# A change to a kernel

A Trainium2 kernel in raw Bass. Each change is traced through the code before it is run; then its result is given, and at the end why.

## The inputs

From the reference program:

~~~python
kernel_name = 'mk_recurrent_d2_jaxref_r8_777ed4'
~~~

The reference program's inputs, by name, type and shape:

~~~text
L0_attn_hidden_states: float32 [8, 512, 128]
L0_attn_W_qkv: float32 [2048, 128]
L0_attn_conv_w: float32 [2048, 1, 4]
L0_attn_W_z: float32 [1024, 128]
L0_attn_W_b: float32 [16, 128]
L0_attn_W_a: float32 [16, 128]
L0_attn_dt_bias: float32 [16]
L0_attn_A_log: float32 [16]
L0_attn_norm_weight: float32 [64]
L0_attn_W_out: float32 [128, 1024]
L0_ffn_ln_g: float32 [128]
L0_ffn_ln_b: float32 [128]
L0_ffn_router_w: float32 [128, 8]
L0_ffn_up_W: float32 [8, 128, 512]
L0_ffn_up_b: float32 [8, 512]
L0_ffn_down_W: float32 [8, 512, 128]
L0_ffn_down_b: float32 [8, 128]
L0_ffn_spec0_W: float32 [2, 512, 512]
L0_ffn_spec0_b: float32 [2, 512]
L0_ffn_ln0_g: float32 [2, 512]
L0_ffn_ln0_b: float32 [2, 512]
L0_ffn_spec1a_W: float32 [2, 512, 256]
L0_ffn_spec1a_b: float32 [2, 256]
L0_ffn_spec1b_W: float32 [2, 256, 512]
L0_ffn_spec1b_b: float32 [2, 512]
L0_ffn_ln1_g: float32 [2, 512]
L0_ffn_ln1_b: float32 [2, 512]
L0_ffn_spec2_W: float32 [2, 512, 512]
L0_ffn_spec2_b: float32 [2, 512]
L1_attn_ln1_w: float32 [128]
L1_attn_ln1_b: float32 [128]
L1_attn_ln2_w: float32 [128]
L1_attn_ln2_b: float32 [128]
L1_attn_q_w: float32 [128, 128]
L1_attn_q_b: float32 [128]
L1_attn_k_w: float32 [128, 128]
L1_attn_k_b: float32 [128]
L1_attn_v_w: float32 [128, 128]
L1_attn_v_b: float32 [128]
L1_attn_o_w: float32 [128, 128]
L1_attn_o_b: float32 [128]
L1_attn_in_proj_w: float32 [128, 512]
L1_attn_conv_w: float32 [256, 4]
L1_attn_conv_b: float32 [256]
L1_attn_x_proj_w: float32 [256, 40]
L1_attn_dt_w: float32 [8, 256]
L1_attn_dt_b: float32 [256]
L1_attn_A_log: float32 [256, 16]
L1_attn_D_param: float32 [256]
L1_attn_ssm_out_w: float32 [256, 128]
L1_attn_mix_weight: float32 [128]
L1_attn_ffn_w1: float32 [128, 512]
L1_attn_ffn_b1: float32 [512]
L1_attn_ffn_w2: float32 [512, 128]
L1_attn_ffn_b2: float32 [128]
L1_ffn_centroids: float32 [8, 128]
L1_ffn_ln_g: float32 [128]
L1_ffn_ln_b: float32 [128]
L1_ffn_w1: float32 [8, 128, 512]
L1_ffn_b1: float32 [8, 512]
L1_ffn_w2: float32 [8, 512, 128]
L1_ffn_b2: float32 [8, 128]
~~~

## The kernel

This version passes the check below. Parts that the changes do not touch are left out, as marked.

~~~python
from contextlib import ExitStack
import concourse.bass as bass
import numpy as np
from concourse import mybir
F32 = mybir.dt.float32
I32 = mybir.dt.int32
BF16 = mybir.dt.bfloat16
ALU = mybir.AluOpType
ACT = mybir.ActivationFunctionType
AX = mybir.AxisListType
EXP_LN = "natural_log_exp_and_others"
P = 128
H = 128
S = 512
CH = S // P
NB = 8
NT = NB * CH
NVH, NKH, DK = 16, 8, 64
NG = 4
# ... lines 20 to 24 left out
E = 8
# ... lines 26 to 29 left out
DB = DI // P
# ... lines 31 to 33 left out
REGION = NT * P
TILE = 256
NTILE = 2 * NT * P // TILE + E - 1
# ... lines 37 to 39 left out
MID_ROW = FB * F + FB // 2 * F
N_SMALL = 26
SMALL = FB * H + H
DOWN_ROW = SMALL + N_SMALL
LN_EPS = 1e-5
# ... lines 45 to 47 left out
    def __init__(self, sem, names, rounds=None):
        self.sem, self.names, self.n, self.first = sem, names, 0, None
        if rounds is not None:
            self.first, total = [], 0
            for one in rounds:
                self.first.append((total, one))
                total += len(one)
    def at(self, rnd, name):
        if self.first is None:
            return self.sem, rnd * len(self.names) + self.names.index(name) + 1
        begin, names = self.first[rnd]
        return self.sem, begin + names.index(name) + 1
    def give(self, rnd, name):
        self.n += 1
        assert self.at(rnd, name)[1] == self.n, (name, rnd, self.n)
        return self.sem
class Loads:
    def __init__(self, sem):
        self.sem, self.n = sem, 0
    def up(self):
        self.n += 16
        return self.sem, 16
    def now(self):
        return self.sem, self.n
class Ctx:
    def __init__(self, nc, stack):
        self.nc, self.stack = nc, stack
        self.w = {}
    def sb(self, name, shape, dtype=F32):
        return self.stack.enter_context(self.nc.sbuf_tensor(name, shape, dtype))
    def sem(self, name):
        return self.nc.alloc_semaphore(name=name)
    def steps(self, name, names=None, rounds=None):
        return Steps(self.sem(name), names, rounds)
    def loads(self, name):
        return Loads(self.sem(name))
def in_turn(programs):
    programs = list(programs)
    while programs:
        for p in list(programs):
            if next(p, "end") == "end":
                programs.remove(p)
def fence(C, *signals):
    nc = C.nc
    for engine in (nc.tensor, nc.scalar, nc.vector, nc.gpsimd, nc.sync):
        for sem, value in signals:
            engine.wait_ge(sem, value)
# ... lines 95 to 102 left out
    for name, shape, value in (("ones", [P, P], 1.0), ("eps_ln", [P, 1], LN_EPS), ("minus_half", [P, CH], -0.5), ("eps_rms", [P, 1], DK * RMS_EPS), ("head_ones", [P, P], 0.0),
                               ("mask_wide", [P, P], 0.0), ("head_of", [P, NH1], HD ** -0.5)):
        C.w[name] = C.sb(name, shape)
        pool.memset(C.w[name][:, :], value).then_inc(wave(), 1)
    ones, head_ones, mask_wide, head_of = (C.w[n] for n in ("ones", "head_ones", "mask_wide", "head_of"))
    before = C.w["before"] = C.sb("before", [P, E, E])
# ... lines 109 to 115 left out
    for name, op, base, mult, step in (("ident", ALU.is_equal, 0, 1, -1), ("mask_strict", ALU.is_ge, -1, -1, 1)):
        C.w[name] = C.sb(name, [P, P])
        pool.affine_select(out=C.w[name][:, :], in_=ones[:, :], compare_op=op, fill=0.0, base=base,
                           pattern=[[step, P]], channel_multiplier=mult).then_inc(wave(), 1)
    ident = C.w["ident"]
# ... lines 121 to 132 left out
    for name, src in (("ident16", ident), ("mask_neg", mask_wide)):
        C.w[name] = C.sb(name, [P, P], BF16)
# ... lines 135 to 140 left out
    ident = w["ident"]
# ... lines 142 to 179 left out
def load_weights(C, ins, loads, names_shapes):
    for name, shape in names_shapes:
        C.w[name] = C.sb(name, shape)
        C.nc.sync.dma_start(C.w[name][tuple(slice(None) for _ in shape)], ins[name]).then_inc(*loads.up())
    return loads.now()
# ... lines 185 to 191 left out
        sb = C.sb
        self.x = [sb(f"g_x{i}", [P, CH, H]) for i in range(2)]
        self.xn_tok = sb("g_xn_tok", [P, CH, H])
        self.xn = [sb(f"g_xn{i}", [P, 3 + S]) for i in range(2)]
        self.stats, self.mv, self.rstd = sb("g_stats", [P, CH, 6]), sb("g_mv", [P, CH, 2]), sb("g_rstd", [P, CH])
# ... lines 197 to 202 left out
        self.x_in = [C.loads(f"g_x_in{i}") for i in range(2)]
# ... lines 204 to 214 left out
    def __init__(self, C):
        sb = C.sb
        self.k = [sb(f"ch_k{i}", [P, NG, HALF]) for i in range(2)]
        self.q = [sb(f"ch_q{i}", [P, NG, HALF]) for i in range(2)]
        self.v = [sb(f"ch_v{i}", [P, NP, HALF]) for i in range(2)]
        self.sz = [sb(f"ch_z{i}", [P, NP, HALF]) for i in range(2)]
        self.pe = C.steps("ch_matmuls", self.PE)
        self.act = C.steps("ch_activations", self.ACT)
        self.dve = C.steps("ch_convolved", self.DVE)
# ... lines 224 to 228 left out
    def __init__(self, C, n, banks):
        def sb(name):
            return C.sb(f"s{n}_{name}", [P, NP, C64])
        self.n, self.bank = n, banks
        self.da = self.up2 = sb("da")
        self.do = self.low2 = sb("do")
        self.up = sb("up")
        self.low = sb("low")
        self.pe = C.steps(f"s{n}_matmuls", self.PE)
        self.act = C.steps(f"s{n}_activations", self.ACT)
        self.dve = C.steps(f"s{n}_vectors", self.DVE)
        self.pool = C.steps(f"s{n}_pool", self.POOL)
class Solved:
    def __init__(self, C, i):
        self.z = C.sb(f"sd_z{i}", [P, NP, C64])
        self.at = C.sb(f"sd_at{i}", [P, NP, C64])
        self.kdec = C.sb(f"sd_kdec{i}", [P, NP, C64])
class State:
    def __init__(self, C, banks):
        sb = C.sb
        self.bank = banks
        self.eg = [sb(f"st_eg{i}", [P, NP, C64]) for i in range(3)]
        self.kg = [sb(f"st_kg{i}", [P, NP, C64]) for i in range(2)]
        self.qd = [sb(f"st_qd{i}", [P, NP, C64]) for i in range(2)]
        self.xp = sb("st_xp", [P, NP, C64])
        self.err = sb("st_err", [P, NP, C64])
        self.s = [sb(f"st_s{i}", [P, NP, C64]) for i in range(2)]
        self.scd = sb("st_scd", [P, NP, C64])
        self.h = [sb(f"st_h{i}", [P, NP, P]) for i in range(3)]
        self.eg_in = [C.loads(f"st_eg_in{i}") for i in range(3)]
        last = NCHUNK - 1
        self.pe = C.steps("st_matmuls", rounds=[["x", "tx"] + (["su"] if m % NCHUNK < last else []) + ["o"] for m in range(NM)])
        self.act = C.steps("st_activations", ["err"])
        self.dve = C.steps("st_vectors", ["xp", "s", "h"])
        self.pool = C.steps("st_pool", rounds=[["kg", "qd"] + (["scd"] if m % NCHUNK < last else []) for m in range(NM)])
        self.zeroed = C.steps("st_zeroed", ["s"])
class Output:
    def __init__(self, C):
        self.sq = C.sb("out_sq", [P, NP // 2, P])
        self.rstd = [C.sb(f"out_rstd{i}", [P, NP // 2, P]) for i in range(2)]
        self.pe = C.steps("out_matmuls", ["n0", "n1", "o"])
        self.act = C.steps("out_activations", ["ln0", "rs0", "ln1", "rs1"])
        self.dve = C.steps("out_copies", ["s0"])
        self.pool = C.steps("out_pool", ["sq0", "sq1", "hn0", "hn1"])
class Emitted:
    def __init__(self, banks):
        self.banks, self.taken = banks, 0
        self.free = [None] * len(banks)
        self.gates, self.half, self.solved, self.chained, self.blocks = -1, -1, [-1, -1], -1, -1
        self.centered, self.routed = False, -1
# ... lines 279 to 291 left out
    ident = w["ident"]
# ... lines 293 to 296 left out
        go.free[n] = signal
# ... lines 298 to 302 left out
        xn = G.xn[b % 2]
# ... lines 304 to 346 left out
        go.half = hf
# ... lines 348 to 423 left out
        go.half = hf
# ... lines 425 to 504 left out
        go.half = hf
# ... lines 506 to 558 left out
        go.half = hf
# ... lines 560 to 584 left out
        go.half = hf
# ... lines 586 to 592 left out
    ident = w["ident"]
    for r in range(NM // 2):
        m = 2 * r + T.n
        b, c, i, t0, s0 = chunk_of(m)
# ... lines 597 to 681 left out
        go.solved[T.n] = r
# ... lines 683 to 721 left out
        go.solved[T.n] = r
# ... lines 723 to 728 left out
        b, c, i, t0, s0 = chunk_of(m)
# ... lines 730 to 744 left out
        dve.tensor_tensor(by_key(T.up), keys(bx[:, 0:256]), by_key(T.da), ALU.mult).then_inc(T.dve.give(r, "up"), 1)
# ... lines 746 to 748 left out
        dve.tensor_tensor(by_key(d.at), keys(bx[:, 256:512]), by_key(T.do), ALU.mult).then_inc(T.dve.give(r, "at"), 1)
# ... lines 750 to 771 left out
        go.solved[T.n] = r
# ... lines 773 to 785 left out
        for _ in range(7):
            yield
        go.solved[T.n] = r
# ... lines 789 to 793 left out
        b, c, i, t0, s0 = chunk_of(m)
# ... lines 795 to 837 left out
        go.chained = m
# ... lines 839 to 848 left out
        go.chained = m
# ... lines 850 to 857 left out
        b, c, i, t0, s0 = chunk_of(m)
# ... lines 859 to 880 left out
        go.chained = m
# ... lines 882 to 885 left out
        b, c, i, t0, s0 = chunk_of(m)
# ... lines 887 to 911 left out
        go.chained = m
# ... lines 913 to 933 left out
        go.chained = m
# ... lines 935 to 945 left out
        go.free[n] = signal
# ... lines 947 to 957 left out
        bank = into(O.dve.at(n, "s0"))
# ... lines 959 to 962 left out
        go.blocks = n
# ... lines 964 to 982 left out
        go.blocks = n
# ... lines 984 to 994 left out
        bank = go.banks[go.take()]
# ... lines 996 to 999 left out
        dve.tensor_copy(C.s0[:, n, :], bank[:, 0:P]).then_inc(O.dve.give(n, "s0"), 1)
        go.blocks = n
# ... lines 1002 to 1031 left out
        go.blocks = n
        yield
class Routed:
    def __init__(self, C):
        sb = C.sb
        self.weight = sb("r_weight", [P, 2, NT])
        self.slot = sb("r_slot", [P, 2, NT], I32)
        self.source_i, self.target_i = sb("r_source_i", [P, NTILE, 2], I32), sb("r_target_i", [P, NTILE, 2], I32)
        self.table_i = sb("r_table_i", [P, NTILE], I32)
        self.plan = C.steps("r_plan", ["count", "over", "tiles", "ends", "starts", "tix0", "tix16", "tix32", "ge", "expert", "cap", "hot", "hs", "first", "hc", "filled",
                                       "tile", "local", "l0", "l1", "region", "lim", "min", "max", "source", "target", "table", "si", "ti", "wi"])
# ... lines 1043 to 1048 left out
        def sb(name, shape, dtype=F32):
            return C.sb(f"m_{name}", shape, dtype)
        self.xn_dram = xn_dram
        self.rs = sb("rs", [P, CH])
        self.logit = sb("logit", [P, CH, E])
        self.order, self.at = sb("order", [P, CH, E]), sb("at", [P, CH])
# ... lines 1055 to 1062 left out
        def on(buf, at, n, m=1):
# ... lines 1064 to 1082 left out
        for _ in range(6):
            yield
        go.routed = b
# ... lines 1086 to 1092 left out
        go.free[n] = signal
# ... lines 1094 to 1103 left out
        bank = into(M.dve.at(b, "raw"))
# ... lines 1105 to 1108 left out
        for _ in range(4):
            yield
        bank = into(M.dve.at(b, "pos"))
# ... lines 1112 to 1116 left out
        go.routed = b
# ... lines 1118 to 1130 left out
        for _ in range(4):
# ... lines 1132 to 1135 left out
        go.routed = b
# ... lines 1137 to 1144 left out
        blocks = slice(b * CH, (b + 1) * CH)
# ... lines 1146 to 1160 left out
        bank = go.banks[go.take()]
        dve.tensor_tensor(M.rs[:, :], G.rstd[:, :], G.rstd[:, :], ALU.mult).then_inc(sig("sq"), 1)
        dve.wait_ge(*was("sq"))
        dve.tensor_tensor(M.rs[:, :], M.rs[:, :], G.mv[:, :, 1], ALU.mult).then_inc(sig("var"), 1)
# ... lines 1165 to 1167 left out
        rs = M.rs[:, :].unsqueeze(2)
# ... lines 1169 to 1195 left out
        bank = go.banks[go.take()]
# ... lines 1197 to 1209 left out
        dve.tensor_reduce(M.slot_f[:, :, :], M.mine[:, :, :].rearrange("p k (c e) -> p k c e", c=CH), AX.X, ALU.add).then_inc(sig("slot"), 1)
# ... lines 1211 to 1216 left out
        go.routed = b
# ... lines 1218 to 1233 left out
        for _ in range(4):
# ... lines 1235 to 1246 left out
        go.routed = b
# ... lines 1248 to 1328 left out
    def __init__(self, C):
        self.rows = C.s0[:, NT // 2:NT, :].rearrange("p c h -> p (c h)")
        self.sums = C.sb("ce_sums", [P, FB])
        self.small = C.sb("ce_small", [P, E, N_SMALL])
        self.load, self.store = C.loads("ce_load"), C.loads("ce_store")
        self.copied = C.loads("ce_copied")
        self.zeros, self.zeroed, self.cleared = C.sb("ce_zeros", [P, 2 * H]), C.loads("ce_zeroed"), C.loads("ce_cleared")
        self.dve = C.steps("ce_vectors", self.DVE)
# ... lines 1337 to 1391 left out
    loaded = 0
# ... lines 1393 to 1411 left out
    go.centered = True
def layer0_delta(C, R, ins, gate_dram, made, t_mid, t_down, routed, answered, xn_dram):
    nc, w = C.nc, C.w
    loaded = load_weights(C, ins, C.loads("weights0"), [
# ... lines 1416 to 1420 left out
    G, X, V, O = Gates(C, gate_dram), Channels(C), State(C, C.bank[4:6]), Output(C)
    T = [Solve(C, n, C.bank[2 * n:2 * n + 2]) for n in range(2)]
    D = [Solved(C, i) for i in range(3)]
    Z = Centered(C)
# ... lines 1425 to 1446 left out
    go = Emitted(shared)
    in_turn([state_sp(C, G, V, go), solved_marks(T[0], go), solved_marks(T[1], go), project_sp(C, G, X, V, T, go, ins), output_marks(go),
             centered_sp(C, Z, ins, t_mid, t_down, go), router_sp(C, G, M, go)])
    go = Emitted(shared)
    in_turn([state_pool(C, G, X, V, go), *(solve_pool(C, G, X, V, D, t, go) for t in T), project_pool(C, G, X, V, T, go), output_pool(C, V, O, go),
             router_pool(C, R, G, M, Z, go, routed)])
    go = Emitted(shared)
    in_turn([state_pe(C, G, X, V, D, T, O, go), *(solve_pe(C, G, X, D, t, go) for t in T), project_pe(C, G, X, V, T, go), output_pe(C, V, O, go),
             router_pe(C, R, G, M, go)])
    go = Emitted(shared)
    in_turn([state_act(C, V, go), *(solve_act(C, G, X, V, D, t, go) for t in T), project_act(C, G, X, V, T, go), output_act(C, V, O, go),
             tables_act(C, Z, ins, t_mid, t_down, routed, answered), router_act(C, R, G, M, go)])
    go = Emitted(shared)
# ... lines 1460 to 1468 left out
        for _ in range(8):
            yield
        go.solved[T.n] = r
# ... lines 1472 to 1476 left out
        for _ in range(4):
            yield
        go.blocks = n
        yield
class TileLine:
# ... lines 1482 to 1484 left out
    def __init__(self, C, n, banks):
        def sb(name, shape):
            return C.sb(f"e{n}_{name}", shape)
        self.n, self.a, self.b = n, banks[0], banks[1]
        self.up_w, self.mid_w, self.down_w = sb("up_w", [P, UP_ROW]), sb("mid_w", [P, MID_ROW]), sb("down_w", [P, DOWN_ROW])
        self.x = sb("x", [P, 2, H])
        self.n_chan = sb("n_chan", [P, TILE])
        self.h1, self.pre, self.sq, self.hid = (sb(name, [P, FB, TILE]) for name in ("h1", "pre", "sq", "hid"))
        self.t1 = sb("t1", [P, 2, TILE])
        self.rstd = sb("rstd", [P, TILE])
        self.out = sb("out", [P, 2, H])
        self.up_in, self.mid_in, self.down_in, self.x_in, self.put = (C.loads(f"e{n}_{name}") for name in ("up_in", "mid_in", "down_in", "x_in", "put"))
        self.tr = C.steps(f"e{n}_transposes", ["tr"])
        self.pe = C.steps(f"e{n}_matmuls", self.PE)
        self.act = C.steps(f"e{n}_activations", self.ACT)
        self.dve = C.steps(f"e{n}_vectors", self.DVE)
# ... lines 1501 to 1506 left out
PRE_B, MID_B, GELU_G, GELU_B, NORM_G, NORM_B, TAKE, ROOT, GELU, PLAIN = 0, 4, 6, 10, 14, 18, 22, 23, 24, 25
# ... lines 1508 to 1510 left out
        for X in lines:
# ... lines 1512 to 1518 left out
        for X, i, stage in tiles_of(k, lines):
# ... lines 1520 to 1566 left out
def tiles_act(C, lines):
    act, w = C.nc.scalar, C.w
    for k in TURNS:
        for X, i, stage in tiles_of(k, lines):
# ... lines 1571 to 1588 left out
            elif stage == 4:
# ... lines 1590 to 1595 left out
                for m in range(FB):
                    act.activation(X.sq[:, m, :], X.pre[:, m, :], ACT.Gelu, bias=X.small(GELU_B + m),
                                   scale=X.small(GELU_G + m)).then_inc(X.act.give(i, f"g{m}"), 1)
            elif stage == 5 and i + 1 < PER_LINE:
                act.wait_ge(*X.tr.at(i + 1, "tr"))
                act.activation(X.n_chan[:, :], X.a[:, 0:TILE], ACT.Identity, bias=w["f_ln_b"][:, 0:1],
                               scale=w["f_ln_g"][:, 0:1]).then_inc(X.act.give(i + 1, "nc"), 1)
def tiles_dve(C, lines):
    dve = C.nc.vector
    def keep(X, i, m):
        bank = X.a if m < 2 else X.b
        dve.tensor_scalar(X.pre[:, m, :], bank[:, m % 2 * TILE:(m % 2 + 1) * TILE], X.small(TAKE), X.small(PRE_B + m),
                          ALU.mult, ALU.add).then_inc(X.dve.give(i, f"a{m}"), 1)
    for k in TURNS:
# ... lines 1610 to 1628 left out
        for X, i, stage in turn:
# ... lines 1630 to 1633 left out
            elif stage == 3:
                for m, made in enumerate(("ba", "bb")):
# ... lines 1636 to 1638 left out
                    pre = X.pre[:, 2 * m:2 * m + 2, :].rearrange("p m t -> p (m t)")
# ... lines 1640 to 1650 left out
def tiles_pool(C, R, lines, tables, routed, answered):
    pool = C.nc.gpsimd
    t_up, t_mid, t_down = tables
    def at(index):
        return bass.IndirectOffsetOnAxis(ap=index, axis=0)
    def weights(X, i, dst, table, loads):
        t = X.n + NLINE * i
        pool.indirect_dma_start(out=dst[:, :], out_offset=None, in_=table, in_offset=at(R.table_i[:, t:t + 1])).then_inc(*loads.up())
    def rows(X, i):
        t = X.n + NLINE * i
        for c in range(2):
            pool.indirect_dma_start(out=X.x[:, c, :], out_offset=None, in_=routed, in_offset=at(R.source_i[:, t, c:c + 1])).then_inc(*X.x_in.up())
# ... lines 1663 to 1667 left out
    for k in TURNS:
        for X, i, stage in tiles_of(k, lines):
            more = i + 1 < PER_LINE
            if stage == 0 and more:
                pool.wait_ge(*X.act.at(i, "h3"))
                weights(X, i + 1, X.up_w, t_up, X.up_in)
            elif stage == 3 and more:
                pool.wait_ge(*X.pe.at(i, "bb"))
                weights(X, i + 1, X.mid_w, t_mid, X.mid_in)
            elif stage == 5:
                if i + 2 < PER_LINE:
                    pool.wait_ge(*X.tr.at(i + 1, "tr"))
                    rows(X, i + 2)
                if i >= 0:
                    t = X.n + NLINE * i
                    pool.wait_ge(*X.dve.at(i, "out"))
                    for c in range(2):
                        pool.indirect_dma_start(out=answered, out_offset=at(R.target_i[:, t, c:c + 1]),
# ... lines 1686 to 1744 stand in the diff
    tiles_pool(C, R, X, tables, routed, answered)
    for x in X:
        nc.gpsimd.wait_ge(*x.put.now())
# ... lines 1748 to 1757 stand in the diff
        self.xn1 = C.sb("xn1", [P, NT, H])
        self.s1 = C.s0
        self.xhat_chan = flat2(self.s1[:, :, :])
        self.slot_i = C.sb("slot_i", [P, NT], I32)
        self.scores = C.sb("scores", [P, E, NT])
def layer1_weights(C, ins):
# ... lines 1764 to 1771 stand in the diff
    for name in ("v_b", "o_b", "mix", "ffn_b2"):
        w[name] = C.sb(name, [P, H])
        nc.sync.dma_start(w[name][:, :], ins[name].partition_broadcast(P)).then_inc(*loads.up())
    w["neg_a1"] = C.sb("neg_a1", [P, DB, DS])
    act, dve = nc.scalar, nc.vector
    ready = C.steps("prep1", ["a", "m", "neg", "add", "inv", "ow", "ob", "rest", "slot", "skip0", "skip1", "ssm"])
# ... lines 1778 to 1780 left out
    act.activation(w["mix"][:, :], w["mix"][:, :], ACT.Exp, scale=-1.0).then_inc(ready.give(0, "m"), 1)
# ... lines 1782 to 1788 left out
    dve.tensor_tensor(w["o_w"][:, :], w["o_w"][:, :], w["mix"][:, :], ALU.mult).then_inc(ready.give(0, "ow"), 1)
# ... lines 1790 to 1794 left out
    dve.tensor_reduce(w["slot_of"][:, :], w["head_of"][:, :].rearrange("p (r s) -> p s r", s=4), AX.X, ALU.add).then_inc(ready.give(0, "slot"), 1)
    w["skip"] = C.sb("skip", [P, DB, P])
    for m in range(DB):
        dve.tensor_scalar(w["skip"][:, m, :], w["ident"][:, :], w["d_param"][:, m:m + 1], None, ALU.mult).then_inc(ready.give(0, f"skip{m}"), 1)
    dve.tensor_tensor(w["ssm_out_w"][:, :, :], w["ssm_out_w"][:, :, :], w["mix"][:, :].unsqueeze(1).to_broadcast([P, DB, H]),
                      ALU.mult).then_inc(ready.give(0, "ssm"), 1)
    return loads.now(), ready.at(0, "ssm")
def rsqrt(C, rstd, mv, steps, r, added, name):
    pool = C.nc.gpsimd
# ... lines 1804 to 1865 stand in the diff
    return ([("scores", s) for s in range(0, 4, slots_at_once(i))] + [("maxima", 0)]
            + [("weights", kt) for kt in range(i + 1)] + [("values", i)])
class Attention:
    def __init__(self, C):
        sb = C.sb
# ... lines 1871 to 1912 left out
class Stage1:
    def __init__(self):
        self.projected, self.attended, self.scanned = -1, -1, -1
        self.free = None
        self.units = 1
def units(line, go):
    while True:
        for _ in range(go.units):
            if next(line, "end") == "end":
                return
        yield
def attention_pe(C, A, Z, T, go):
# ... lines 1925 to 1961 left out
    for b in range(NB):
# ... lines 1963 to 2017 left out
            end(b * CH + CH - 1, n)
            yield
        go.attended = b
        if b + 1 < NB:
# ... lines 2022 to 2028 stand in the diff
        if b >= 2:
            act.wait_ge(*Z.pe.at(b - 2, "z1"))
            act.wait_ge(*A.in_pe.at(b - 2, "v"))
        act.activation(A.x_chan[b % 2][:, :], R.xhat_chan[:, b * S:(b + 1) * S], ACT.Identity, scale=w["pre_w"][:, 0:1],
                       bias=w["pre_b"][:, 0:1]).then_inc(A.in_act.give(b, "x"), 1)
# ... lines 2034 to 2037 left out
        act.activation(A.q[:, :], C.bank[0][:, :], ACT.Identity, bias=w["q_b"][:, 0:1]).then_inc(A.in_act.give(b, "q"), 1)
# ... lines 2039 to 2041 left out
        act.activation(A.k[b % 2][:, :], C.bank[1][:, :], ACT.Identity, bias=w["k_b"][:, 0:1]).then_inc(A.in_act.give(b, "k"), 1)
# ... lines 2043 to 2045 left out
    def end(t, n):
        b, i = t // CH, t % CH
        if n == 0:
            act.wait_ge(*A.pe.at(t, f"o{i}"))
            if t:
                act.wait_ge(*A.end_pe.at(t - 1, "tr"))
            act.activation(A.o_raw[:, :], obank[:, :], ACT.Copy).then_inc(A.end_act.give(t, "raw"), 1)
        elif n == 2:
# ... lines 2054 to 2056 left out
            act.activation(A.o_chan[b % 2][:, i * P:(i + 1) * P], obank[:, 0:P], ACT.Copy).then_inc(A.end_act.give(t, "oc"), 1)
# ... lines 2058 to 2177 left out
class StateSpace:
    CONV = sum([[f"c{m}{j}" for j in (3, 2, 1, 0)] for m in range(DB)], [])
    N_ROWS, N_H = 3, 3
    def __init__(self, C):
# ... lines 2182 to 2268 left out
def state_space_act(C, A, Z, T, go):
    act, w = C.nc.scalar, C.w
    b5, b6 = C.bank[5], C.bank[6]
    for b in range(NB):
# ... lines 2273 to 2309 left out
        def decays(n):
# ... lines 2311 to 2314 left out
            for m in range(DB):
                act.activation(Z.da[n % 2][:, m, m:], Z.dt[:, m, m:], ACT.Exp,
                               scale=w["neg_a1"][:, m, n:n + 1]).then_inc(Z.act.give(b, f"a{n}_{m}"), 1)
# ... lines 2318 to 2326 left out
def state_space_dve(C, A, Z, T, go):
    dve, w = C.nc.vector, C.w
    for b in range(NB):
# ... lines 2330 to 2356 left out
        def drive(n):
            rows, loaded = Z.rows_of(b, n)
# ... lines 2359 to 2369 left out
        for n in range(DS):
# ... lines 2371 to 2376 left out
            rows, _ = Z.rows_of(b, n)
            dve.wait_ge(*was(f"s{n}"))
            dve.tensor_tensor(h[:, :, :], rows[:, 1, :].unsqueeze(1).to_broadcast([P, DB, S]), h[:, :, :], ALU.mult).then_inc(sig(f"m{n}"), 1)
# ... lines 2380 to 2388 left out
def state_space_pool(C, Z, go):
# ... lines 2390 to 2393 left out
    for b in range(NB):
        while go.projected < b:
            yield
        for _ in range(7 + 2 * DS):
            yield
# ... lines 2399 to 2407 stand in the diff
        self.act = C.steps("tl_activations", ["nc", "h0", "h1", "h2", "h3"])
        self.pool = C.steps("tl_powers", ["va", "rs"])
        self.dve = C.steps("tl_vectors", ["x2", "ob", *LN4, "n0", "n1", "n2", "n3", "fb", "end"])
def tail_pe(C, A, Z, T, go):
    pe, w, bank = C.nc.tensor, C.w, C.bank[7]
    for b in range(NB):
# ... lines 2414 to 2436 left out
        t.then_inc(T.pe.give(b, "tr"), 1)
# ... lines 2438 to 2455 left out
def tail_act(C, A, Z, T, go):
    act, w, bank = C.nc.scalar, C.w, C.bank[7]
    for b in range(NB):
        while min(go.attended, go.scanned) < b:
            yield
        yield
        yield
        yield
        act.wait_ge(*T.pe.at(b, "tr"))
        act.activation(T.n_chan[:, :], bank[:, :], ACT.Identity, bias=w["mid_b"][:, 0:1], scale=w["mid_w"][:, 0:1]).then_inc(T.act.give(b, "nc"), 1)
        yield
        for m in range(FB):
            act.wait_ge(*T.pe.at(b, f"u{m}"))
            if m == 0 and b:
                act.wait_ge(*T.pe.at(b - 1, "dn"))
            act.activation(T.hid[:, m, :], bank[:, :], ACT.Gelu, bias=w["ffn_b1"][:, m:m + 1]).then_inc(T.act.give(b, f"h{m}"), 1)
            yield
        yield
        yield
# ... lines 2475 to 2521 left out
class Selection:
# ... lines 2523 to 2525 left out
    def __init__(self, C):
# ... lines 2527 to 2585 left out
def selection_dve(C, R, G, go):
    dve, w, bank = C.nc.vector, C.w, C.bank[7]
    cap, scores = NB * S // E, R.scores
# ... lines 2589 to 2603 left out
    for x in range(E - 1):
# ... lines 2605 to 2650 left out
        dve.tensor_copy(G.total[:, :], G.excl[:, 0, NT:NT + 1]).then_inc(sig("sum"), 1)
# ... lines 2652 to 2661 left out
        dve.tensor_tensor(G.avail[:, :], G.avail[:, :], G.picks[:, x, :], ALU.subtract).then_inc(sig("avail"), 1)
# ... lines 2663 to 2676 left out
    dve.tensor_tensor(G.pos[:, :, :], G.pos[:, :, :], G.picks[:, :, :], ALU.mult).then_inc(last.give(0, "mine"), 1)
    dve.wait_ge(*last.at(0, "mine"))
    dve.tensor_reduce(G.slot_f[:, :], G.pos[:, :, :].rearrange("p e t -> p t e"), AX.X, ALU.add).then_inc(last.give(0, "slot"), 1)
    dve.wait_ge(*last.at(0, "slot"))
    dve.tensor_copy(R.slot_i[:, :], G.slot_f[:, :]).then_inc(last.give(0, "done"), 1)
# ... lines 2682 to 2705 stand in the diff
    in_turn([attention_dve(C, A, Z, T, go), units(state_space_dve(C, A, Z, T, go), go), tail_dve(C, R, A, Z, T, go), selection_dve(C, R, G, go)])
    fence(C, T.dve.at(NB - 1, "end"), T.act.at(NB - 1, "h3"), G.last.at(0, "done"), Z.dve.at(NB - 1, "f"), A.end_act.at(NB * CH - 1, "oc"))
class Expert1:
    def __init__(self, C, n, banks):
        self.bank, self.n = banks, n
        self.tok = C.sb(f"x{n}_tok", [P, CH, H])
        self.n_tok = C.sb(f"x{n}_n_tok", [P, CH, H])
        self.n_chan = C.sb(f"x{n}_n_chan", [P, S])
        self.hid = C.sb(f"x{n}_hid", [P, FB, S])
        self.out = C.sb(f"x{n}_out", [P, CH, H])
        self.stats, self.mv, self.rstd = C.sb(f"x{n}_stats", [P, CH, 6]), C.sb(f"x{n}_mv", [P, CH, 2]), C.sb(f"x{n}_rstd", [P, CH])
        self.load, self.store = C.loads(f"x{n}_load"), C.loads(f"x{n}_store")
        self.pe = C.steps(f"x{n}_matmuls", ["tr", "u0", "u1", "u2", "u3", "dn"])
        self.act = C.steps(f"x{n}_activations", ["nc", "h0", "h1", "h2", "h3"])
        self.pool = C.steps(f"x{n}_powers", ["va", "rs"])
        self.dve = C.steps(f"x{n}_vectors", [*LN4, "n0", "n1", "n2", "n3", "out"])
def expert1_sp(C, X, routed, answered, scattered):
    sp = C.nc.sync
    for r, x in enumerate(range(X.n, E, 2)):
# ... lines 2725 to 2728 left out
        sp.dma_start(X.tok[:, :, :], routed[x * S:(x + 1) * S, :].rearrange("(c p) h -> p c h", p=P)).then_inc(*X.load.up())
# ... lines 2730 to 2732 left out
        sp.dma_start(answered[x * S:(x + 1) * S, :].rearrange("(c p) h -> p c h", p=P), X.out[:, :, :]).then_inc(*X.store.up())
# ... lines 2734 to 2805 left out
def layer1_experts(C, R, ins, outs, routed, answered):
# ... lines 2807 to 2811 left out
    loaded = loads.now()
# ... lines 2813 to 2825 left out
    for n in range(NT):
        nc.gpsimd.indirect_dma_start(out=hg[:, n, :], out_offset=None, in_=answered,
                                     in_offset=bass.IndirectOffsetOnAxis(ap=R.slot_i[:, n:n + 1], axis=0)).then_inc(*gather.up())
# ... lines 2829 to 2834 left out
    for b in range(NB):
# ... lines 2836 to 2838 left out
        dve.wait_ge(*summed.at(b, "mul"))
        dve.tensor_tensor(rows(C.x_tok, b), rows(C.x_tok, b), rows(R.s1, b), ALU.add).then_inc(summed.give(b, "out"), 1)
    for b in range(NB):
        act.wait_ge(*summed.at(b, "in"))
        act.activation(rows(hg, b), rows(hg, b), ACT.Silu).then_inc(gated.give(b, "silu"), 1)
    for b in range(NB):
        nc.sync.wait_ge(*summed.at(b, "out"))
        nc.sync.dma_start(outs["out"][b].rearrange("(c p) h -> p c h", p=P), C.x_tok[:, b * CH:(b + 1) * CH, :]).then_inc(*stored.up())
    fence(C, stored.now(), gated.at(NB - 1, "silu"))
def build(nc, ins, outs):
    with ExitStack() as whole:
# ... lines 2850 to 2855 left out
        routed = nc.dram_tensor("routed", [NT * P, H], F32).ap()
        answered = nc.dram_tensor("answered", [NT * P, H], F32).ap()
        t_mid = nc.dram_tensor("table_mid", [E * P, MID_ROW], F32).ap()
        t_down = nc.dram_tensor("table_down", [E * P, DOWN_ROW], F32).ap()
        routed0 = nc.dram_tensor("routed0", [E * REGION, H], F32).ap()
        answered0 = nc.dram_tensor("answered0", [(E - 1) * REGION + (NTILE + 1) * TILE, H], F32).ap()
        bc_dram = nc.dram_tensor("bc_scratch", [NB, 2, DS, S], F32).ap()
        C.s0 = C.sb("s0", [P, NT, H])
        xn_dram = nc.dram_tensor("xn_scratch", [NB, S, H], F32).ap()
        w = C.w
        w["f_ln_g"], w["f_ln_b"] = C.sb("f_ln_g", [P, 1]), C.sb("f_ln_b", [P, 1])
        routing = Routed(C)
        with ExitStack() as C.stack:
# ... lines 2869 to 2882 stand in the diff
                layer1_experts(C, R, ins, outs, routed, answered)
def host_layout(x):
    a = {}
    heads = np.array(SLOT_HEADS)
    def three(rows):
        out = np.zeros((96, rows.shape[1]), rows.dtype)
# ... lines 2889 to 2962 left out
def kernel(**inputs):
# ... lines 2964 to 2968 left out
    ins = {k[3:]: nc.dram_tensor(k, v.shape, F32, kind="ExternalInput").ap() for k, v in arrays.items()}
# ... lines 2970 to 2972 left out
~~~

## The check

Each version is built for the chip and then run in the instruction-level simulator with its race detector on. The run must end, and the outputs must be finite and agree with the reference within bounds. A version can fail by a data race, a semaphore race, a deadlock, NaN or inf, wrong values, a read of memory that it has not written, or a refusal by the build. The simulator fills memory that was never written with NaN and refuses most reads of bytes that still belong to an earlier tile.

## Change 1, to the kernel above

~~~diff
--- before.py
+++ after.py
@@ -1686,59 +1686,134 @@
                                                 in_=X.out[:, c, :], in_offset=None).then_inc(*X.put.up())
                     if more:
                         weights(X, i + 1, X.down_w, t_down, X.down_in)
-class Sums:
-    def __init__(self, C, n, X, xn):
-        self.n, self.xn = n, xn
-        self.rows = X.h1[:, :, :].rearrange("p m t -> p (m t)").rearrange("p (k h) -> p k h", h=H)
-        self.acc = X.hid[:, 0:2, :].rearrange("p m t -> p (m t)").rearrange("p (c h) -> p c h", h=H)
-        self.got = C.loads(f"y{n}_got")
-        self.dve = C.steps(f"y{n}_sums", [f"a{c}" for c in range(CH)] + [f"b{c}" for c in range(CH)] + ["mul", "out"])
-        self.act = C.steps(f"y{n}_silu", ["silu"])
-def sums_pool(C, R, Y, answered):
-    pool = C.nc.gpsimd
-    for r, b in enumerate(range(Y.n, NB, 2)):
-        if r:
-            pool.wait_ge(*Y.dve.at(r - 1, f"b{CH - 1}"))
+class Between:
+    def __init__(self, C, X, xn):
+        self.xn = xn
+        self.rows = [x.h1[:, :, :].rearrange("p m t -> p (m t)").rearrange("p (k h) -> p k h", h=H) for x in X[:2]]
+        self.acc = [x.hid[:, 0:2, :].rearrange("p m t -> p (m t)").rearrange("p (c h) -> p c h", h=H) for x in X[:2]]
+        self.n_tok = [x.pre[:, 0:2, :].rearrange("p m t -> p (m t)").rearrange("p (c h) -> p c h", h=H) for x in X[:2]]
+        self.n_chan = [x.pre[:, 2:4, :].rearrange("p m t -> p (m t)") for x in X[:2]]
+        self.stats, self.mv, self.var, self.rstd = ([C.sb(f"y{n}_{name}", shape) for n in range(2)] for name, shape in (
+            ("stats", [P, CH, 6]), ("mv", [P, CH, 2]), ("var", [P, 2, CH]), ("rstd", [P, 2, CH])))
+        self.got = [C.loads(f"y{n}_got") for n in range(2)]
+        apply = sum([[f"x{c}", f"n{c}"] for c in range(CH)], [])
+        self.dve = C.steps("y_vectors", rounds=[
+            ([f"a{c}" for c in range(CH)] + [f"b{c}" for c in range(CH)] if b < NB else []) + (apply if 0 < b <= NB else [])
+            + (["mul", "out"] + sum([[f"s{c}", f"v{c}"] for c in range(CH)], []) if b < NB else []) + (["sc"] if b >= 2 else [])
+            for b in range(NB + 2)])
+        self.act = C.steps("y_activations", rounds=[(["silu"] if b < NB else []) + (["xh", "nc"] if b else []) for b in range(NB + 1)])
+        self.pool = C.steps("y_powers", ["v0", "v1", "rs"])
+        self.pe = C.steps("y_matmuls", rounds=[(["tr"] if b < NB else []) + (["ct"] if b else []) for b in range(NB + 1)])
+def between_pool(C, R, Y, answered):
+    pool, w = C.nc.gpsimd, C.w
+    def gathers(b):
+        if b >= 2:
+            pool.wait_ge(*Y.dve.at(b - 2, f"b{CH - 1}"))
         for k in range(2):
             for c in range(CH):
                 t = b * CH + c
-                pool.indirect_dma_start(out=Y.rows[:, k * CH + c, :], out_offset=None, in_=answered,
-                                        in_offset=bass.IndirectOffsetOnAxis(ap=R.slot[:, k, t:t + 1], axis=0)).then_inc(*Y.got.up())
-        yield
-def sums_act(C, Y):
-    act = C.nc.scalar
-    for r, b in enumerate(range(Y.n, NB, 2)):
-        act.wait_ge(*Y.dve.at(r, f"b{CH - 1}"))
-        act.activation(Y.acc[:, :, :], Y.acc[:, :, :], ACT.Silu).then_inc(Y.act.give(r, "silu"), 1)
-        yield
-def sums_dve(C, R, Y):
+                pool.indirect_dma_start(out=Y.rows[b % 2][:, k * CH + c, :], out_offset=None, in_=answered,
+                                        in_offset=bass.IndirectOffsetOnAxis(ap=R.slot[:, k, t:t + 1], axis=0)).then_inc(*Y.got[b % 2].up())
+    gathers(0)
+    gathers(1)
+    for b in range(NB):
+        var, v = Y.var[b % 2], Y.mv[b % 2][:, :, 1]
+        pool.wait_ge(*Y.dve.at(b, f"v{CH - 1}"))
+        if b >= 2:
+            pool.wait_ge(*Y.dve.at(b - 1, f"n{CH - 1}"))
+        pool.tensor_scalar(var[:, 0, :], v, LN_EPS, None, ALU.add).then_inc(Y.pool.give(b, "v0"), 1)
+        pool.tensor_scalar(var[:, 1, :], v, 1.0 + LN_EPS, LN_EPS * LN_EPS, ALU.mult, ALU.add).then_inc(Y.pool.give(b, "v1"), 1)
+        pool.wait_ge(*Y.pool.at(b, "v1"))
+        pool.tensor_tensor(Y.rstd[b % 2][:, :, :], var[:, :, :], w["minus_half"][:, :].unsqueeze(1).to_broadcast([P, 2, CH]),
+                           ALU.pow).then_inc(Y.pool.give(b, "rs"), 1)
+        if b + 2 < NB:
+            gathers(b + 2)
+def between_act(C, L, Y, loaded):
+    act, w = C.nc.scalar, C.w
+    act.wait_ge(*loaded)
+    for b in range(NB + 1):
+        if b < NB:
+            act.wait_ge(*Y.dve.at(b, f"b{CH - 1}"))
+            act.activation(Y.acc[b % 2][:, :, :], Y.acc[b % 2][:, :, :], ACT.Silu).then_inc(Y.act.give(b, "silu"), 1)
+        if b:
+            bank = C.bank[6 + (b - 1) % 2]
+            act.wait_ge(*Y.pe.at(b - 1, "tr"))
+            act.activation(L.xhat_chan[:, (b - 1) * S:b * S], bank[:, :], ACT.Copy).then_inc(Y.act.give(b, "xh"), 1)
+            if b >= 3:
+                act.wait_ge(*Y.pe.at(b - 2, "ct"))
+            act.activation(Y.n_chan[(b - 1) % 2], bank[:, :], ACT.Identity, scale=w["m_ln_g"][:, 0:1],
+                           bias=w["m_ln_b"][:, 0:1]).then_inc(Y.act.give(b, "nc"), 1)
+def between_pe(C, Y, loaded):
+    pe, w = C.nc.tensor, C.w
+    pe.wait_ge(*loaded)
+    for b in range(NB + 1):
+        if b < NB:
+            pe.wait_ge(*Y.dve.at(b + 1, f"n{CH - 1}"))
+            if b >= 2:
+                pe.wait_ge(*Y.dve.at(b, "sc"))
+            for c in range(CH):
+                t = pe.transpose(C.bank[6 + b % 2][:, c * P:(c + 1) * P], Y.n_tok[b % 2][:, c, :], w["ident"][:, :])
+            t.then_inc(Y.pe.give(b, "tr"), 1)
+        if b:
+            pe.wait_ge(*Y.act.at(b, "nc"))
+            for c in range(CH):
+                t = pe.matmul(C.bank[6 + (b - 1) % 2][:, c * E:(c + 1) * E], Y.n_chan[(b - 1) % 2][:, c * P:(c + 1) * P], w["centroids"][:, :],
+                              start=True, stop=True)
+            t.then_inc(Y.pe.give(b, "ct"), 1)
+def between_dve(C, R, L, Y):
     dve = C.nc.vector
-    for r, b in enumerate(range(Y.n, NB, 2)):
+    for b in range(NB + 2):
         blocks = slice(b * CH, (b + 1) * CH)
-        dve.wait_ge(Y.got.sem, 16 * 2 * CH * (r + 1))
-        if r:
-            dve.wait_ge(*Y.dve.at(r - 1, "out"))
-        for c in range(CH):
-            t = b * CH + c
-            dve.scalar_tensor_tensor(out=Y.acc[:, c, :], in0=Y.rows[:, c, :], scalar=R.weight[:, 0, t:t + 1], in1=Y.xn[:, t, :],
-                                     op0=ALU.mult, op1=ALU.add).then_inc(Y.dve.give(r, f"a{c}"), 1)
-        for c in range(CH):
-            t = b * CH + c
-            dve.wait_ge(*Y.dve.at(r, f"a{c}"))
-            dve.scalar_tensor_tensor(out=Y.acc[:, c, :], in0=Y.rows[:, CH + c, :], scalar=R.weight[:, 1, t:t + 1], in1=Y.acc[:, c, :],
-                                     op0=ALU.mult, op1=ALU.add).then_inc(Y.dve.give(r, f"b{c}"), 1)
-        yield
-        dve.wait_ge(*Y.act.at(r, "silu"))
-        dve.tensor_tensor(Y.acc[:, :, :], Y.acc[:, :, :], C.s0[:, blocks, :], ALU.mult).then_inc(Y.dve.give(r, "mul"), 1)
-        dve.wait_ge(*Y.dve.at(r, "mul"))
-        dve.tensor_tensor(C.x_tok[:, blocks, :], C.x_tok[:, blocks, :], Y.acc[:, :, :], ALU.add).then_inc(Y.dve.give(r, "out"), 1)
-def layer0_mixture(C, R, x_in, tables, routed, answered, xn_dram):
+        if b < NB:
+            rows, acc = Y.rows[b % 2], Y.acc[b % 2]
+            dve.wait_ge(Y.got[b % 2].sem, 16 * 2 * CH * (b // 2 + 1))
+            if b >= 2:
+                dve.wait_ge(*Y.dve.at(b - 2, "out"))
+            for c in range(CH):
+                t = b * CH + c
+                dve.scalar_tensor_tensor(out=acc[:, c, :], in0=rows[:, c, :], scalar=R.weight[:, 0, t:t + 1], in1=Y.xn[:, t, :],
+                                         op0=ALU.mult, op1=ALU.add).then_inc(Y.dve.give(b, f"a{c}"), 1)
+            for c in range(CH):
+                t = b * CH + c
+                dve.wait_ge(*Y.dve.at(b, f"a{c}"))
+                dve.scalar_tensor_tensor(out=acc[:, c, :], in0=rows[:, CH + c, :], scalar=R.weight[:, 1, t:t + 1], in1=acc[:, c, :],
+                                         op0=ALU.mult, op1=ALU.add).then_inc(Y.dve.give(b, f"b{c}"), 1)
+        if 0 < b <= NB:
+            n = (b - 1) % 2
+            dve.wait_ge(*Y.pool.at(b - 1, "rs"))
+            if b >= 3:
+                dve.wait_ge(*Y.pe.at(b - 3, "tr"))
+            for c in range(CH):
+                t = (b - 1) * CH + c
+                dve.tensor_scalar(L.xn1[:, t, :], C.x_tok[:, t, :], Y.mv[n][:, c, 0:1], Y.rstd[n][:, 0, c:c + 1],
+                                  ALU.subtract, ALU.mult).then_inc(Y.dve.give(b, f"x{c}"), 1)
+                dve.tensor_scalar(Y.n_tok[n][:, c, :], C.x_tok[:, t, :], Y.mv[n][:, c, 0:1], Y.rstd[n][:, 1, c:c + 1],
+                                  ALU.subtract, ALU.mult).then_inc(Y.dve.give(b, f"n{c}"), 1)
+        if b < NB:
+            stats, mv = Y.stats[b % 2], Y.mv[b % 2]
+            dve.wait_ge(*Y.act.at(b, "silu"))
+            dve.tensor_tensor(acc, acc, C.s0[:, blocks, :], ALU.mult).then_inc(Y.dve.give(b, "mul"), 1)
+            dve.wait_ge(*Y.dve.at(b, "mul"))
+            dve.tensor_tensor(C.x_tok[:, blocks, :], C.x_tok[:, blocks, :], acc, ALU.add).then_inc(Y.dve.give(b, "out"), 1)
+            dve.wait_ge(*Y.dve.at(b, "out"))
+            for c in range(CH):
+                t = b * CH + c
+                dve.bn_stats(stats[:, c, :], C.x_tok[:, t, :]).then_inc(Y.dve.give(b, f"s{c}"), 1)
+                dve.wait_ge(*Y.dve.at(b, f"s{c}"))
+                dve.bn_aggr(mv[:, c, :], stats[:, c, :]).then_inc(Y.dve.give(b, f"v{c}"), 1)
+        if b >= 2:
+            dve.wait_ge(*Y.pe.at(b - 1, "ct"))
+            dve.tensor_copy(L.scores[:, :, (b - 2) * CH:(b - 1) * CH],
+                            C.bank[6 + b % 2][:, 0:CH * E].rearrange("p (c e) -> p e c", c=CH)).then_inc(Y.dve.give(b, "sc"), 1)
+def layer0_mixture(C, R, L, ins, x_in, tables, routed, answered, xn_dram):
     nc, w = C.nc, C.w
     X = [TileLine(C, n, C.bank[2 * n:2 * n + 2]) for n in range(NLINE)]
     xn = C.sb("r_xn", [P, NT, H])
     xn_in = C.loads("xn_in")
     nc.scalar.dma_start(xn[:, :, :], xn_dram.rearrange("b (c p) h -> p (b c) h", p=P)).then_inc(*xn_in.up())
-    Y = [Sums(C, n, X[n], xn) for n in range(2)]
+    Y = Between(C, X, xn)
+    norm_w = C.loads("norm_weights")
+    load_weights(C, ins, norm_w, [("m_ln_g", [P, 1]), ("m_ln_b", [P, 1]), ("centroids", [P, E])])
     tiles_pe(C, X)
     tiles_act(C, X)
     tiles_dve(C, X)
@@ -1748,10 +1823,11 @@
     nc.vector.wait_ge(*xn_in.now())
     for loads in x_in:
         nc.vector.wait_ge(*loads.now())
-    in_turn([sums_pool(C, R, y, answered) for y in Y])
-    in_turn([sums_act(C, y) for y in Y])
-    in_turn([sums_dve(C, R, y) for y in Y])
-    fence(C, *(y.dve.at(NB // 2 - 1, "out") for y in Y))
+    between_pool(C, R, Y, answered)
+    between_act(C, L, Y, norm_w.now())
+    between_pe(C, Y, norm_w.now())
+    between_dve(C, R, L, Y)
+    fence(C, Y.dve.at(NB + 1, "sc"), Y.act.at(NB, "nc"))
 LN4 = sum([[f"s{c}", f"a{c}"] for c in range(CH)], [])
 class Layer1:
     def __init__(self, C):
@@ -1764,8 +1840,8 @@
     nc, w = C.nc, C.w
     loads = C.loads("weights1")
     load_weights(C, ins, loads, [
-        *[(name, [P, 1]) for name in ("pre_w", "pre_b", "mid_w", "mid_b", "m_ln_g", "m_ln_b", "q_b", "k_b")],
-        ("centroids", [P, E]), ("q_w", [P, H]), ("k_w", [P, H]), ("v_w", [P, H]), ("o_w", [P, H]), ("ssm_out_w", [P, DB, H]),
+        *[(name, [P, 1]) for name in ("pre_w", "pre_b", "mid_w", "mid_b", "q_b", "k_b")],
+        ("q_w", [P, H]), ("k_w", [P, H]), ("v_w", [P, H]), ("o_w", [P, H]), ("ssm_out_w", [P, DB, H]),
         ("in_proj_w", [P, 2 * DI]), ("conv1", [P, DB, 4]), ("conv1_b", [P, DB]), ("dt_in_w", [P, DB, DTR]), ("bc_w", [P, DB, 2 * DS]),
         ("dt_w", [DTR, DI]), ("dt_b", [P, DB]), ("a_log1", [P, DB, DS]), ("d_param", [P, DB]), ("ffn_w1", [P, FF]), ("ffn_b1", [P, FB]),
         ("ffn_w2", [P, FB, H])])
@@ -1804,62 +1880,6 @@
     pool.tensor_scalar(rstd[:, :], mv[:, :, 1], LN_EPS, None, ALU.add).then_inc(steps.give(r, added), 1)
     pool.wait_ge(*steps.at(r, added))
     pool.tensor_tensor(rstd[:, :], rstd[:, :], C.w["minus_half"][:, :], ALU.pow).then_inc(steps.give(r, name), 1)
-class Norms1:
-    def __init__(self, C):
-        self.stats, self.mv, self.rstd = C.sb("n1_stats", [P, CH, 6]), C.sb("n1_mv", [P, CH, 2]), C.sb("n1_rstd", [P, CH])
-        self.n_tok, self.n_chan = C.sb("n1_tok", [P, CH, H]), C.sb("n1_chan", [P, S])
-        self.pe = C.steps("n1_matmuls", ["tr", "ct"])
-        self.act = C.steps("n1_activations", ["xh"])
-        self.dve = C.steps("n1_vectors", [f"x{n}" for n in LN4] + [f"xn{c}" for c in range(CH)]
-                           + [f"y{n}" for n in LN4] + [f"yn{c}" for c in range(CH)] + ["nc", "sc"])
-        self.pool = C.steps("n1_powers", ["va1", "rs1", "va2", "rs2"])
-def norms1_pe(C, R, N):
-    pe, w = C.nc.tensor, C.w
-    for b in range(NB):
-        bank = C.bank[b % 2]
-        if b >= 2:
-            pe.wait_ge(*N.dve.at(b - 2, "sc"))
-        for c in range(CH):
-            pe.wait_ge(*N.dve.at(b, f"yn{c}"))
-            t = pe.transpose(bank[:, c * P:(c + 1) * P], N.n_tok[:, c, :], w["ident"][:, :])
-        t.then_inc(N.pe.give(b, "tr"), 1)
-        pe.wait_ge(*N.dve.at(b, "nc"))
-        for c in range(CH):
-            t = pe.matmul(bank[:, c * E:(c + 1) * E], N.n_chan[:, c * P:(c + 1) * P], w["centroids"][:, :], start=True, stop=True)
-        t.then_inc(N.pe.give(b, "ct"), 1)
-def norms1_act(C, R, N):
-    act, w = C.nc.scalar, C.w
-    for b in range(NB):
-        act.wait_ge(*N.pe.at(b, "tr"))
-        act.activation(R.xhat_chan[:, b * S:(b + 1) * S], C.bank[b % 2][:, :], ACT.Copy).then_inc(N.act.give(b, "xh"), 1)
-def norms1_pool(C, N):
-    pool = C.nc.gpsimd
-    for b in range(NB):
-        for va, rs, t in (("va1", "rs1", "x"), ("va2", "rs2", "y")):
-            pool.wait_ge(*N.dve.at(b, f"{t}a{CH - 1}"))
-            rsqrt(C, N.rstd, N.mv, N.pool, b, va, rs)
-def norms1_dve(C, R, N):
-    dve, w = C.nc.vector, C.w
-    for b in range(NB):
-        rows = slice(b * CH, (b + 1) * CH)
-        for src, dst, t, rs in ((C.x_tok[:, rows, :], R.xn1[:, rows, :], "x", "rs1"), (R.xn1[:, rows, :], N.n_tok, "y", "rs2")):
-            for c in range(CH):
-                if t == "y":
-                    dve.wait_ge(*N.dve.at(b, f"xn{c}"))
-                dve.bn_stats(N.stats[:, c, :], src[:, c, :]).then_inc(N.dve.give(b, f"{t}s{c}"), 1)
-                dve.wait_ge(*N.dve.at(b, f"{t}s{c}"))
-                dve.bn_aggr(N.mv[:, c, :], N.stats[:, c, :]).then_inc(N.dve.give(b, f"{t}a{c}"), 1)
-            dve.wait_ge(*N.pool.at(b, rs))
-            for c in range(CH):
-                dve.tensor_scalar(dst[:, c, :], src[:, c, :], N.mv[:, c, 0:1], N.rstd[:, c:c + 1],
-                                  ALU.subtract, ALU.mult).then_inc(N.dve.give(b, f"{t}n{c}"), 1)
-        dve.wait_ge(*N.act.at(b, "xh"))
-        if b:
-            dve.wait_ge(*N.pe.at(b - 1, "ct"))
-        dve.tensor_scalar(N.n_chan[:, :], R.xhat_chan[:, b * S:(b + 1) * S], w["m_ln_g"][:, 0:1], w["m_ln_b"][:, 0:1],
-                          ALU.mult, ALU.add).then_inc(N.dve.give(b, "nc"), 1)
-        dve.wait_ge(*N.pe.at(b, "ct"))
-        dve.tensor_copy(R.scores[:, :, rows], C.bank[b % 2][:, 0:CH * E].rearrange("p (c e) -> p e c", c=CH)).then_inc(N.dve.give(b, "sc"), 1)
 def slots_at_once(i):
     return (4, 2, 1, 1)[i]
 def attention_turns(i):
@@ -2022,7 +2042,7 @@
             while go.scanned < b - 1:
                 yield
             yield from inputs(b + 1)
-def attention_act(C, R, A, Z, T, go, normed):
+def attention_act(C, R, A, Z, T, go):
     act, w = C.nc.scalar, C.w
     obank = C.bank[4]
     def inputs(b):
@@ -2399,9 +2419,10 @@
         go.scanned = b
         yield
 class Tail:
-    def __init__(self, C, N):
+    def __init__(self, C):
         self.x2 = C.sb("tl_x2", [P, CH, H])
-        self.n_tok, self.n_chan = N.n_tok, N.n_chan
+        self.n_tok = C.sb("tl_n_tok", [P, CH, H])
+        self.n_chan = C.sb("tl_n_chan", [P, S])
         self.hid = C.sb("tl_hid", [P, FB, S])
         self.stats, self.mv, self.rstd = C.sb("tl_stats", [P, CH, 6]), C.sb("tl_mv", [P, CH, 2]), C.sb("tl_rstd", [P, CH])
         self.pe = C.steps("tl_matmuls", ["mo", "mx", "tr", "u0", "u1", "u2", "u3", "dn"])
@@ -2682,24 +2703,15 @@
 def layer1_block(C, R, ins, bc_dram):
     nc = C.nc
     loaded, prepared = layer1_weights(C, ins)
-    N, A, Z, G = Norms1(C), Attention(C), StateSpace(C), Selection(C)
-    T = Tail(C, N)
+    A, Z, T, G = Attention(C), StateSpace(C), Tail(C), Selection(C)
     for engine in (nc.tensor, nc.scalar, nc.vector, nc.gpsimd):
         engine.wait_ge(*loaded)
         engine.wait_ge(*prepared)
-    norms1_pe(C, R, N)
-    norms1_act(C, R, N)
-    norms1_dve(C, R, N)
-    norms1_pool(C, N)
-    normed = N.dve.at(NB - 1, "sc")
-    nc.tensor.wait_ge(*normed)
-    nc.scalar.wait_ge(*normed)
-    nc.vector.wait_ge(*normed)
     state_space_sp(C, Z, bc_dram)
     go = Stage1()
     in_turn([attention_pe(C, A, Z, T, go), units(state_space_pe(C, A, Z, go), go), tail_pe(C, A, Z, T, go), selection_pe(C, G, go)])
     go = Stage1()
-    in_turn([attention_act(C, R, A, Z, T, go, normed), units(state_space_act(C, A, Z, T, go), go), tail_act(C, A, Z, T, go)])
+    in_turn([attention_act(C, R, A, Z, T, go), units(state_space_act(C, A, Z, T, go), go), tail_act(C, A, Z, T, go)])
     go = Stage1()
     in_turn([attention_pool(C, A, Z, T, go), units(state_space_pool(C, Z, go), go), tail_pool(C, T, go), selection_pool(C, G, go)])
     go = Stage1()
@@ -2869,14 +2881,14 @@
             layer0_delta(C, routing, ins, gate_dram, made, t_mid, t_down, routed0, answered0, xn_dram)
         C.stack = whole
         C.x_tok = C.sb("x_tok", [P, NT, H])
+        R = Layer1(C)
         x_in = [C.loads(f"x_in{b}") for b in range(NB)]
         for b in range(NB):
             nc.scalar.dma_start(C.x_tok[:, b * CH:(b + 1) * CH, :], ins["x"][b].rearrange("(c p) h -> p c h", p=P)).then_inc(*x_in[b].up())
         with ExitStack() as C.stack:
-            layer0_mixture(C, routing, x_in, (ins["t_up"], t_mid, t_down), routed0, answered0, xn_dram)
+            layer0_mixture(C, routing, R, ins, x_in, (ins["t_up"], t_mid, t_down), routed0, answered0, xn_dram)
         with ExitStack() as layer1:
             C.stack = layer1
-            R = Layer1(C)
             with ExitStack() as C.stack:
                 layer1_block(C, R, ins, bc_dram)
             with ExitStack() as C.stack:
~~~

### Trace

1. Hunks in order.
 - `Sums` with its three programs becomes `Between` with pool, act, pe and dve programs. These touch `h1`, `hid` and `pre` of lines 0 and 1, banks 6 and 7, `L.xn1`, `L.xhat_chan` (which is `s0`) and `L.scores`. The semaphores are `y0_got`, `y1_got` and four step counters.
 - `layer0_mixture` takes `L` and `ins`, and loads `m_ln_g`, `m_ln_b` and `centroids`. The fence changes.
 - `weights1` loses those three names.
 - `Norms1` and its programs go.
 - `attention_act` loses `normed`.
 - `Tail` gets its own `n_tok` and `n_chan`.
 - `layer1_block` loses the norms and the three `normed` waits.
 - `build` makes `R` before the mixture, in `whole`.

2. Counters. DVE round 0 is a0-3, b0-3, mul, out, s0, v0, ..., v3, so 18 values. Rounds 1 add x0, n0, ..., n3 between b3 and mul, so 26. Rounds 2 to 7 add `sc` at the end, so 27. Round 8 is x/n and sc, 9 values, and round 9 is sc alone. `between_dve` gives in that order: a, b, then x and n interleaved, mul, out, s and v interleaved, sc. ACT: round 0 silu; rounds 1-7 silu, xh, nc; round 8 xh, nc. PE: tr; then tr, ct; then ct. Pool: v0, v1, rs per round. Every `give` assertion holds.

3. Gathers. Round 0 uses rows[0] with `got[0]` waited at 16·2·4·1 = 128; round 1 uses `got[1]` at 128; round 6 waits `got[0]` at 128·4 = 512. Can two blocks be in flight on one semaphore? `gathers(b + 2)` first waits `Y.dve.at(b, "b3")`, and b3 follows the DVE's full-count wait for block b. Only one block is in flight per semaphore, and rows are no longer being read when overwritten.

4. Statistics. Does the pool read finished moments? It waits `Y.dve.at(b, f"v{CH - 1}")`; the counter includes v0-v2. `rs` waits v1, whose count includes v0. `rstd[b % 2]` was last read by DVE in round b-1 on block b-2, and the pool waits n3 of round b-1. DVE rewrites `mv[n]` two rounds on, after having waited `rs`, so the pool's reads are over. DVE's own read of `mv` in round b+1 follows `Y.pool.at(b, "rs")`, which itself waited v3.

5. Formula. With first variance v, the normalised rows have variance v/(v+e). The combined factor is (v(1+e)+e²)^-0.5. The code has `1.0 + LN_EPS, LN_EPS * LN_EPS, ALU.mult, ALU.add`. That agrees, and the mean of the second norm is zero. The pow operands are `[P, 2, CH]` and `minus_half` `[P, CH]` broadcast on the new middle dim, all in SBUF. The pointer scalars of the two DVE ops are both fp32.

6. First trip of the pipeline. DVE round 0 ends with v3 for block 0. The pool gives rs(0). DVE round 1: a/b of block 1, then x/n of block 0. PE round 0 waits `dve.at(1, n3)` and transposes into bank 6. ACT round 0 does silu(0); ACT round 1 does silu(1), then waits pe tr(0), writes xhat block 0 and `n_chan[0]`. PE round 1 waits dve.at(2, n3), transposes block 1 into bank 7, then waits act.at(1, nc) and writes ct of block 0 in bank 6, columns 0-31. DVE round 2 waits `pe.at(1, "ct")` and copies bank 6 to scores 0:4.

7. Is there a cycle? DVE round 2's sc needs PE round 1, which needs n3 of DVE round 2. That n3 is given before sc. The n3 needs rs(1), from v3 of round 1. Round 2's silu needs ACT round 1 to end, which needs pe tr(0), from n3 of round 1. A middle trip, DVE round 5: n needs pe.at(2, tr), from n3 of round 3; silu(5) follows ACT round 4, needing tr(3), from n3 of round 4, and pe.at(2, ct), from act.at(2, nc); sc waits pe.at(4, ct), needing n3 of round 5 and act.at(4, nc). All of it is earlier. Last: DVE 8 applies block 7, sc waits pe.at(7, ct); PE 8 waits act.at(8, nc), which waits tr(7); DVE 9 waits pe.at(8, ct) and reads bank 6+9%2 = 7 into scores 28:32. Block 7 lives in bank 7. It ends.

8. PSUM reuse. Could PE transpose block b into the bank while DVE copies block b-2? PE waits `dve.at(b, "sc")`, and also n3 of round b+1, which is later still. ct overwrites columns that ACT reads twice; the wait on `nc`, whose count includes xh, orders it. Each matmul starts its own group and never accumulates, so bits cleared over the bank do no harm; the Trainium skill's PSUM page says `first_mm` clears bits, not data. ACT and PE then work on opposite banks.

9. `n_chan[(b-1) % 2]`: the previous user is block b-3, whose ct is in PE round b-2; ACT waits exactly that for b >= 3. `n_tok[n]`: previous block b-3, and DVE waits `pe.at(b - 3, "tr")`, where block b-3 is transposed in round b-3. Both match. `acc` reuse waits out(b-2).

10. `xhat_chan` lies on `s0`. Could ACT overwrite gate rows still needed? In round b it writes columns (b-1)·512 to b·512, that is block b-1 of `s0`. DVE reads that block in `mul` of round b-1, before n3 of round b, which precedes tr(b-1). Later blocks are untouched. Closed by the ACT wait on `tr`.

11. The aliased tile buffers. `pre` is new here: n_tok takes 0:2, n_chan 2:4, disjoint. ACT's last `g{m}` reads come before its silu(0), which DVE waits before round 1's first n_tok write. The pool's `wait_ge(*x.put.now())` follows the last `out` of each line, downstream of its matmuls, and all DVE rounds wait gathers issued after it. `h1` has 8·128 = 1024 elements, so the views fit.

12. Lines and banks. NTILE = 2·32·128/256 + 7 = 39, and `X.n + NLINE * i` points to three lines, banks 0-5; 6 and 7 are free. NLINE itself is left out, but n3 is ordered after all lines' puts anyway.

13. Space. R adds 16 KiB of `xn1`, 1 KiB of scores and 128 B to the mixture. With F = 512 (its line is left out), a line is about 40 KiB, three 120; s0, x_tok, xn and xn1 are 64; constants and plans a few more. About 190-195 KiB against 208, not tight. Layer 1 itself does not grow.

14. Removed waits and names. The fence waits last sc and last nc on all engines. It covers PE (ct waited), pool (rs waited), xn1 (earlier DVE counts) and xhat (earlier ACT count). The dropped `normed` waits are thereby replaced. The norm weights are waited by ACT and PE before use. Their scope ends with the mixture, and no printed line in layer 1 names them; formerly their scope ended before the experts. No printed line in `attention_act` reads `normed`; its body is partly left out.

15. Weighing: no fault was found. The riskiest new access is ACT's write of `xhat_chan` over `s0`, closed by `act.wait_ge(*Y.pe.at(b - 1, "tr"))`. What remains is the unseen space total and unseen uses of removed names. A pass is forecast.

Verdict before the run: it passes the check (chance of passing: 88 in 100).

### Result

The version passed the check. It also gave the right result on a Trainium2 chip.

## Why change 1 passed

A near version failed with a data race:

~~~text
RaceCondition: Single-core race (core 0)
READ(m_ln_b) without proper synchronization with prior op WRITE(m_ln_b) that updates norm_weights to 32, but this READ only waited on norm_weights >= 0. The prior op is SDMA packets on HWDGE queue of SP (qSPDynamicHW) engines 0,1,2,3,4,5,6,7,8,9,10,11,12,13,14,15 (#176 on engine 0).
Prior Instruction I-37817 :  SP DMACopy out=[dt.float32@m_ln_b_set:[[1, 128], [1, 1]]] in=[dt.float32@in_m_ln_b_set:[[1, 128], [1, 1]]] queue=qSPDynamicHW mode=Copy oob_is_err=True cce_op=AluOpType.bypass single_packet=False ant_dge_precooked=True  update:S[norm_weights]+=16
[cut]
~~~

From that version to this one:

~~~diff
--- before.py
+++ after.py
@@ -1813,6 +1813,6 @@
     nc.scalar.dma_start(xn[:, :, :], xn_dram.rearrange("b (c p) h -> p (b c) h", p=P)).then_inc(*xn_in.up())
     Y = Between(C, X, xn)
-    loads = C.loads("norm_weights")
-    load_weights(C, ins, loads, [("m_ln_g", [P, 1]), ("m_ln_b", [P, 1]), ("centroids", [P, E])])
+    norm_w = C.loads("norm_weights")
+    load_weights(C, ins, norm_w, [("m_ln_g", [P, 1]), ("m_ln_b", [P, 1]), ("centroids", [P, E])])
     tiles_pe(C, X)
     tiles_act(C, X)
@@ -1825,6 +1825,6 @@
         nc.vector.wait_ge(*loads.now())
     between_pool(C, R, Y, answered)
-    between_act(C, L, Y, loads.now())
-    between_pe(C, Y, loads.now())
+    between_act(C, L, Y, norm_w.now())
+    between_pe(C, Y, norm_w.now())
     between_dve(C, R, L, Y)
     fence(C, Y.dve.at(NB + 1, "sc"), Y.act.at(NB, "nc"))
~~~

The easiest place to break is the wait on the three new weights in `layer0_mixture`. `load_weights(C, ins, norm_w, ...)` issues three loads, so `norm_w.now()` is `norm_weights` at 3·16 = 48. `between_act` and `between_pe` both begin with a wait on it, ahead of their reads of `m_ln_g`, `m_ln_b` and `centroids`.

The counter's own name keeps this right. The near version called it `loads`, and the same function then runs `for loads in x_in:` before the two calls. By Python's scoping (from the code), `loads` is afterwards the last of the eight `x_in` counters. `loads.now()` then gives that counter's semaphore at 16, a wait that exists but says nothing about the weights.

The message fits. `m_ln_b` is the second load and takes `norm_weights` to 32, while its reader "only waited on norm_weights >= 0". The reader is cut; it is likely the ACT activation with `bias=w["m_ln_b"][:, 0:1]`. By the same lines the PE read of `centroids` was unguarded too (not run as a message of its own). The Trainium skill's DMA page gives the rule: only the full completion count says that the data has landed.

The rest of the pipeline closes as well: ACT overwrites block b-1 of `s0` only after `act.wait_ge(*Y.pe.at(b - 1, "tr"))`.

The trace in hindsight. The forecast was right. Steps 7 to 10 decided it: the rounds, banks and buffer reuse recount correctly. 

Step 14 says only "The norm weights are waited by ACT and PE before use". That is true here, but it did not follow the name passed in past `for loads in x_in:`, nor form the value 48, so the place where the near version broke was not tested.

Step 12 took "three lines" with NLINE left out. Step 13 took F = 512 and a line size with `UP_ROW` left out. The pass settles that the build found space, and that no use of a removed name in left-out lines stops it; it does not confirm the estimate of 190-195 KiB.

To carry over. When a change loads new weights and passes their counter on to later programs, follow the Python variable from the load to the wait, through any loop that reuses its name, and check that semaphore and value are those of the loads.
